# A change to a kernel

A Trainium2 kernel in Tile. Each change is traced through the code before it is run; then its result is given, and at the end why.

## The inputs

From the reference program:

~~~python
kernel_name = 'mk_macaron_d4_jaxref_r8_278f67'
~~~

The reference program's inputs, by name, type and shape:

~~~text
L0_attn_x: float32 [1, 2048, 128]
L0_attn_Wq: float32 [128, 1024]
L0_attn_Wk: float32 [128, 256]
L0_attn_Wv: float32 [128, 256]
L0_attn_Wconv: float32 [1536, 4]
L0_attn_Wa: float32 [128, 16]
L0_attn_Walpha: float32 [128, 16]
L0_attn_Wb: float32 [128, 4]
L0_attn_A_log: float32 [16]
L0_attn_dt_bias: float32 [16]
L0_attn_norm_w: float32 [64]
L0_attn_Wo: float32 [1024, 128]
L0_ffn_router_w: float32 [8, 128]
L0_ffn_router_b: float32 [8]
L0_ffn_expert_w: float32 [8, 128, 128]
L0_ffn_expert_b: float32 [8, 128]
L1_attn_W_in: float32 [128, 384]
L1_attn_b_in: float32 [384]
L1_attn_W_out: float32 [128, 128]
L1_attn_b_out: float32 [128]
L1_ffn_rw1: float32 [128, 128]
L1_ffn_rb1: float32 [128]
L1_ffn_rw2: float32 [128, 8]
L1_ffn_rb2: float32 [8]
L1_ffn_we1: float32 [8, 128, 512]
L1_ffn_be1: float32 [8, 512]
L1_ffn_we2: float32 [8, 512, 128]
L1_ffn_be2: float32 [8, 128]
L2_attn_guidance_trajectories: float32 [64, 128]
L2_ffn_router_gate: float32 [8, 128]
L2_ffn_w_gate: float32 [8, 512, 128]
L2_ffn_router_up: float32 [8, 128]
L2_ffn_w_up: float32 [8, 512, 128]
L2_ffn_router_down: float32 [8, 512]
L2_ffn_w_down: float32 [8, 128, 512]
L3_attn_a: float32 [128]
L3_attn_b: float32 [128]
L3_attn_w_out: float32 [128, 128]
L3_attn_b_out: float32 [128]
L3_ffn_router_w: float32 [128, 16]
L3_ffn_wg_r: float32 [16, 128, 32]
L3_ffn_wu_r: float32 [16, 128, 32]
L3_ffn_wd_r: float32 [16, 32, 128]
L3_ffn_wg_s: float32 [2, 128, 64]
L3_ffn_wu_s: float32 [2, 128, 64]
L3_ffn_wd_s: float32 [2, 64, 128]
~~~

## The kernel

This version passes the check below. Parts that the changes do not touch are left out, as marked.

~~~python
# ... lines 1 to 3 stand in the diff
import concourse.tile as tile
from concourse import bass_utils, mybir
from concourse._compat import with_exitstack
F32 = mybir.dt.float32
BF16 = mybir.dt.bfloat16
AF = mybir.ActivationFunctionType
ALU = mybir.AluOpType
AX = mybir.AxisListType
PSUM = bass.MemoryType.PSUM
DRAM = bass.MemoryType.DRAM
P = 128
T = 2048
NT = T // P
BLK = 512
NB = T // BLK
BIG = 3.0e38
# ... lines 20 to 22 left out
class Net:
    def __init__(self, ctx, tc, ins):
# ... lines 25 to 27 left out
        self.x = self.keep("x", [P, T])
        for b in range(NB):
            nc.sync.dma_start(self.x[:, blk(b)], ins["xT"][:, blk(b)])
        c = self.load("c128", [P, C_END])
        self.vec = self.load("vec", [P, V_END])
        self.row = self.keep("row", [P, R_END])
# ... lines 34 to 39 left out
        self.ident_bf = self.half("ident_bf", self.ident)
        with self.tc.tile_pool(name="sel", bufs=1) as pool:
            for name in ("sel8", "sel16"):
                sel = self.load(name, list(_SHAPES[name]), pool, tag="sel")
                setattr(self, name, self.half(f"{name}_bf", sel, P))
        self.avg = self.keep("avg", [P, P])
        nc.vector.memset(self.avg, 1.0 / P)
        self.center = self.keep("center", [P, P])
        self.quarter = self.keep("quarter", [P, 4, P])
# ... lines 49 to 52 left out
        self.eps = self.keep("eps", [P, 2])
        nc.vector.memset(self.eps[:, 0:1], 1e-5)
        nc.vector.memset(self.eps[:, 1:2], 1e-6)
    def keep(self, name, shape):
        return self.cpool.tile(shape, F32, tag=name, name=name)
    def half(self, name, src, rows=None, pool=None):
        n = src.shape[0]
        t = (pool or self.cpool).tile([rows or n] + list(src.shape[1:]), BF16, tag=name, name=name)
# ... lines 61 to 70 left out
    def layernorm(self, pool):
        nc, tc = self.nc, self.tc
        xn = pool.tile([P, T], F32, tag="xn", name="xn")
        with tc.tile_pool(name="ln_s", bufs=2) as sp, tc.tile_pool(
            name="ln_p", bufs=3, space=PSUM
        ) as pp:
            var = pp.tile([P, BLK], F32, tag="var", name="ln_var", bufs=1)
            for b in range(NB):
                mean = pp.tile([P, BLK], F32, tag="bc", name="ln_mean")
                nc.tensor.matmul(mean, lhsT=self.avg, rhs=self.x[:, blk(b)], start=True, stop=True)
                nc.vector.tensor_tensor(xn[:, blk(b)], self.x[:, blk(b)], mean, ALU.subtract)
                sq = sp.tile([P, BLK], F32, tag="sq", name="ln_sq")
                nc.scalar.activation(sq, xn[:, blk(b)], AF.Square)
# ... lines 84 to 90 left out
            for b in range(NB):
                rb = pp.tile([P, BLK], F32, tag="bc", name="ln_rb")
# ... lines 93 to 96 left out
    def norm(self, sp, bank, b, xn=None, temp=None, wait=1):
        nc = self.nc
        ps = bank("ln_c")
        nc.tensor.matmul(ps, lhsT=self.center, rhs=self.x[:, blk(b)], start=True, stop=True)
        sq = sp.tile([P, BLK], F32, tag="sq", name="ln_sq") if temp is None else temp("ln_sq")
        nc.scalar.activation(sq, ps, AF.Square)
        if xn is None:
            xn = sp.tile([P, BLK], F32, tag="xn", name="ln_xn")
        nc.scalar.copy(xn, ps)
        yield 3
        var = bank("ln_var")[:, 0:P]
        std = sp.tile([P, P], F32, tag="std", name="ln_std")
        for i in range(4):
            nc.tensor.matmul(
                var[32 * i : 32 * i + 32],
                lhsT=self.avg[:, 0:32],
                rhs=sq[:, i * P : (i + 1) * P],
                start=True,
                stop=True,
            )
        nc.scalar.activation(std, var, AF.Sqrt, bias=self.eps[:, 0:1])
        yield 4
        nc.vector.reciprocal(std, std)
        yield wait
        rb = bank("ln_rb")
        for i in range(4):
            nc.tensor.matmul(
                rb[:, i * P : (i + 1) * P], lhsT=self.quarter[:, i, :], rhs=std, start=True, stop=True
            )
        yield 2
        nc.vector.tensor_tensor(xn, xn, rb, ALU.mult)
        yield 1
        return xn
    def first_of_max(self, sp, l, E, k, oh=None):
# ... lines 131 to 143 left out
    def weights(self, sp, l, E, mode):
# ... lines 145 to 152 left out
        if mode != "top1":
# ... lines 154 to 156 left out
            _, oh2 = self.first_of_max(sp, l2, E, 2)
# ... lines 158 to 177 left out
    def rows_in_parts(self, sp, bank, cmb, rows):
# ... lines 179 to 193 left out
        ct = rows(3 * n, BF16)
# ... lines 195 to 200 left out
        ps = bank("rt_cf_ps")
# ... lines 202 to 205 left out
        d = dp.tile([16, BLK], F32, tag="ct", name="rt_cd", bufs=4)[0:n]
# ... lines 207 to 209 left out
    def logits(self, sp, bank, src, w, E, bias=None):
        nc = self.nc
        n = w.shape[1]
        ps = bank("rt_lg")[:, 0 : 4 * n]
# ... lines 214 to 223 left out
    def biases(self, y, b3, ct, first=False):
# ... lines 225 to 242 left out
def blk(b):
    return slice(b * BLK, (b + 1) * BLK)
# ... lines 245 to 248 left out
class Flow:
    def __init__(self, net, ctx, large, temps=5, works=0, small=2, mids=None, wides=None):
        self.net, self.temps, self.works, self.small = net, temps, works, small
        self.mids, self.wides = mids, wides
        self.sp = ctx.enter_context(net.tc.tile_pool(name="f_s", bufs=small))
        self.pp = ctx.enter_context(net.tc.tile_pool(name="f_p", bufs=2, space=PSUM))
        self.large = large
        self.kp = ctx.enter_context(net.tc.tile_pool(name="f_r", bufs=1))
        self.dp = ctx.enter_context(net.tc.tile_pool(name="f_d", bufs=1, space=DRAM))
# ... lines 258 to 269 left out
    def temp(self, name):
        return (self.wides or self.sp).tile([P, BLK], F32, tag="t", name=name, bufs=self.temps)
    def work(self, name):
        if not self.works:
            return self.temp(name)
        return self.sp.tile([P, BLK], F32, tag="j", name=name, bufs=self.works)
    def wide(self, name):
        return (self.wides or self.sp).tile([P, 4, BLK], F32, tag="wide", name=name, bufs=self.large)
    def mid(self, name):
        return self.mids.tile([P, 4, BLK], F32, tag="mid", name=name)
    def h(self, name):
        return self.pp.tile([P, BLK], F32, tag="h", name=name, bufs=3)
    def y(self, name):
        return self.pp.tile([P, BLK], F32, tag="y", name=name, bufs=1)
    def bank(self, name):
        return self.pp.tile([P, BLK], F32, tag="sm", name=name, bufs=self.small)
    def bank2(self, name):
        return self.pp.tile([P, 2 * BLK], BF16, tag="sm", name=name, bufs=self.small)
    def norm(self, b, xn=None, temp=None, wait=1):
        return self.net.norm(self.sp, self.bank, b, xn, temp, wait)
# ... lines 290 to 301 left out
    def spread(self, sel, ct):
        cb = self.pp.tile([P, BLK], F32, tag="cb", name="cb", bufs=4 - self.small)
        self.net.nc.tensor.matmul(cb, lhsT=sel, rhs=ct, start=True, stop=True)
        return cb
    def run(self, steps):
        steps[0].head()
        for step, after in zip(steps, steps[1:] + [None]):
            if after is not None:
                after.head()
            step.body()
class Step:
    def __init__(self, head, body):
        made = []
        self.head = lambda: made.append(whole(head()))
        self.body = lambda: whole(body(made[0]))
class Weave:
    def __init__(self, slack, beside):
        self.slack, self.beside = slack, beside
        self.clock, self.active, self.waiting = 0, [], []
        self.done, self.made, self.late = set(), {}, None
        self.requests = []
    def job(self, name, after, parts, slack=None):
# ... lines 324 to 335 left out
    def pump(self):
        for each in list(self.waiting):
            count = sum(job[3] is None for job in self.active)
            if each[1] <= self.done and (each[3] is not None or count < self.beside):
                self.waiting.remove(each)
# ... lines 341 to 344 left out
        while self.requests and self.requests[0][1] in self.done and self.requests[0][2]():
            name, _, _, bring = self.requests.pop(0)
            bring()
            self.done.add(name)
    def finish(self, needs):
        while not needs <= self.done:
# ... lines 351 to 354 left out
            mine = [each for each in self.waiting if each[0] in needs]
            if mine and mine[0][1] <= self.done:
                self.waiting.remove(mine[0])
# ... lines 358 to 372 left out
    def run(self, bodies):
        for name, needs, body in bodies:
            self.finish(set(needs))
            parts, count = body(), 0
            for more in parts:
                self.clock += 1
                count += 1
                if more == "late":
                    self.late = name, parts
                    break
                if count == 2 and self.late is not None:
                    self.end_late()
                self.pump()
            else:
                self.done.add(name)
        if self.late is not None:
            self.end_late()
def moe_top1(net, fl, w):
    nc = net.nc
    def head(b):
        xn = yield from fl.norm(b)
        src = lambda i: xn[:, i * P : (i + 1) * P]
        l = yield from fl.logits(src, w["rw0"], 8, net.row[:, R_RB0 : R_RB0 + 8])
        return xn, (yield from fl.router(l, 8, "top1"))
    def body(b, made):
        xn, ct = made
        y = fl.y("f0_y")
        for e in range(8):
            cb = fl.spread(net.sel8[:, e, :], ct)
            xs = fl.temp("f0_xs")
            nc.vector.tensor_tensor(xs, xn, cb, ALU.mult)
            nc.tensor.matmul(y, lhsT=w["w0"][:, e, :], rhs=xs, start=e == 0, stop=False)
            yield
        net.biases(y, w["eb0"], ct)
        net.add_to_x(b, y, 0.5)
    return [Step(lambda b=b: head(b), lambda made, b=b: body(b, made)) for b in range(NB)]
def gated_attention(net, w):
    nc, tc = net.nc, net.tc
    with ExitStack() as ctx:
        kp = ctx.enter_context(tc.tile_pool(name="ga_k", bufs=1))
        xn = net.layernorm(kp)
        pp = ctx.enter_context(tc.tile_pool(name="ga_p", bufs=2, space=PSUM))
        def half(name, src, rows=None):
            return net.half(f"ga_{name}", src, rows, kp)
        with tc.tile_pool(name="ga_c", bufs=1) as cp:
# ... lines 418 to 421 left out
        sp = ctx.enter_context(tc.tile_pool(name="ga_s", bufs=2))
# ... lines 423 to 434 left out
        for each in diags:
            for d in each:
                nc.gpsimd.memset(d.rearrange("p b c d -> p (b c d)"), 0.0)
        def temp(name):
            return sp.tile([P, BLK], F32, tag="t", name=name, bufs=5)
        def bank(name):
            return pp.tile([P, BLK], F32, tag="pj", name=name)
        def rows_of(parts, n, name):
# ... lines 443 to 446 left out
        def small(tag, n):
# ... lines 448 to 571 left out
        def chunk(b, i, p, made):
# ... lines 573 to 622 left out
            if not last:
# ... lines 624 to 649 left out
                for h in range(2):
                    part = slice(64 * h, 64 * h + 64)
# ... lines 652 to 657 left out
            for step in range(3):
                s_ps = pp.tile([P, 2, BLK], F32, tag="ds", name="ga_s")
                for h in range(2):
                    part = slice(64 * h, 64 * h + 64)
# ... lines 662 to 751 left out
        made = [{} for _ in range(NB)]
        for _ in prepare(0, made[0]):
            pass
        for b in range(NB):
            todo = [chunk(b, i, p, made[b]) for i in range(4) for p in range(2)]
            beside = [output(b - 1, made[b - 1])] if b else []
            beside += [prepare(b + 1, made[b + 1])] if b + 1 < NB else []
            beside = (step for each in beside for step in each)
            active = []
            while todo or active:
                if todo and len(active) < 4:
                    active.append(todo.pop(0))
                active = [s for s in active if next(s, active) is not active]
# ... lines 765 to 768 left out
        for _ in output(NB - 1, made[NB - 1]):
            pass
def moe_silu(net, fl, w):
# ... lines 772 to 781 left out
    def body(b, xn, weights):
# ... lines 783 to 785 left out
        def first(e, c):
            if c == 0:
                hs[e] = fl.wide("f1_h")
# ... lines 789 to 793 left out
        def weigh(e, c, cb):
            nc.vector.tensor_tensor(hs[e][:, c, :], hs[e][:, c, :], cb, ALU.mult)
# ... lines 796 to 808 left out
        cb = spread(0)
        for c in range(4):
            weigh(0, c, cb)
        for e in range(1, 9):
            if e < 8:
                cb = spread(e)
            for c in range(4):
                if e < 8:
                    first(e, c)
                    weigh(e, c, cb)
# ... lines 819 to 821 left out
        t = fl.temp("f1_t")
# ... lines 823 to 825 left out
def silu_steps(net, fl, w, more):
    routed, products = moe_silu(net, fl, w)
    def head(b):
        xn = yield from fl.norm(b)
        return xn, (yield from routed(xn, fl.router))
    def body(b, made):
        xn, ct = made
        spread = lambda e: fl.spread(net.sel8[:, e, :], ct)
        beside = more.get(b, iter(()))
        for _ in products(b, xn, lambda: (spread, lambda y: net.biases(y, w["be2"], ct, True))):
            next(beside, None)
            yield
        for _ in beside:
            pass
    return [Step(lambda b=b: head(b), lambda made, b=b: body(b, made)) for b in range(NB)]
class Slots:
    PARTS = ((0, 1), (2,), (3,))
    def __init__(self, net, w, ctx):
        nc, tc = net.nc, net.tc
        self.net, self.w = net, w
        kp = self.kp = ctx.enter_context(tc.tile_pool(name="s_k", bufs=1))
        dp = self.dp = ctx.enter_context(tc.tile_pool(name="s_d", bufs=1, space=DRAM))
        keep = lambda name, shape, dtype=F32: kp.tile(shape, dtype, tag=name, name=f"s_{name}")
        parts = range(len(self.PARTS))
        self.part = {b: k for k, blocks in enumerate(self.PARTS) for b in blocks}
        self.many = [4 * len(blocks) for blocks in self.PARTS]
        self.tiles = [2 * n + 7 for n in self.many]
        w["be2f"] = keep("be2f", [8, P])
        nc.sync.dma_start(w["be2f"], net.ins["be2"][0:8])
        self.run = {}
        for n in set(self.many):
            self.run[n] = keep(f"run{n}", [P, 8, n])
            nc.vector.memset(self.run[n], 1.0)
            nc.vector.memset(self.run[n][:, :, 0:1], 0.0)
        one = keep("one", [P, 24])
        nc.vector.memset(one, 1.0)
        self.one = one
        self.number = keep("number", [P, 24])
        nc.vector.tensor_tensor_scan(self.number, one, one, -1.0, ALU.mult, ALU.add)
        self.full = keep("full", [P, 8])
        nc.vector.tensor_scalar(self.full, self.number[:, 0:8], float(P), None, ALU.mult)
        many, U32 = self.many, mybir.dt.uint32
        self.oh = [keep(f"oh{k}", [P, 2, many[k], 8]) for k in parts]
        self.cmb = [keep(f"cmb{k}", [P, many[k], 8]) for k in parts]
        self.share = [keep(f"share{k}", [P, 2, many[k]]) for k in parts]
        self.slot = [keep(f"slot{k}", [P, 2 * many[k]], U32) for k in parts]
        self.expert = [keep(f"expert{k}", [P, 24], U32) for k in parts]
# ... lines 873 to 887 stand in the diff
        first = 4 * self.PARTS[k].index(b)
        at = slice(first, first + 4)
        xn = yield from net.norm(sp, bank, b, temp("s_xn"), temp, 3)
        xb = net.x[:, blk(b)]
        nc.vector.scalar_tensor_tensor(xb, xn, 0.5, xb, ALU.mult, ALU.add)
        ps = bank("s_r_ps")
        nc.tensor.matmul(ps, lhsT=w["rw1"], rhs=xn, start=True, stop=True)
        r = temp("s_r")
        nc.scalar.activation(r, ps, AF.Silu, bias=net.col(V_RB1))
        ps = bank("s_t_ps")
        for i in range(4):
            nc.tensor.transpose(ps[:, i * P : (i + 1) * P], xn[:, i * P : (i + 1) * P], net.ident)
        xt = self.rows_of[b] = held("s_xt")
        nc.scalar.copy(xt, ps)
        yield 3
        src = lambda i: r[:, i * P : (i + 1) * P]
        l = yield from net.logits(sp, bank, src, w["rw2"], 8, net.row[:, R_RB2 : R_RB2 + 8])
# ... lines 905 to 908 left out
        mx, _ = net.first_of_max(sp, l, 8, 1, oh1)
# ... lines 910 to 914 left out
        nc.vector.scalar_tensor_tensor(l2, oh1, -BIG, l, ALU.mult, ALU.add)
# ... lines 916 to 931 left out
    def sort(self, k, bank, temp):
        nc, net, n = self.net.nc, self.net, self.many[k]
        oh = self.oh[k]
        space = temp("s_sort")
        m, total, before = (space[:, i * n * 8 : (i + 1) * n * 8] for i in range(3))
# ... lines 937 to 941 left out
        tiles = lambda a: a.rearrange("p (t e) -> p t e", e=8)
        experts = lambda a: a.rearrange("p (e t) -> p e t", e=8)
        nc.vector.tensor_tensor(tiles(m), oh[:, 0], oh[:, 1], ALU.add)
        yield 1
        ps = bank("s_c_ps")
# ... lines 947 to 952 left out
        nc.vector.tensor_tensor_scan(
            before, self.run[n].rearrange("p e t -> p (e t)"), total, 0.0, ALU.mult, ALU.add
        )
        nc.vector.tensor_tensor(
            over_full,
            experts(before)[:, :, n - 1 : n].to_broadcast([P, 8, 8]),
            self.full.unsqueeze(1).to_broadcast([P, 8, 8]),
# ... lines 960 to 968 left out
        nc.vector.tensor_tensor(
            tiles(total), ps[:, 0 : n * 8].rearrange("p (t e) -> p t e", e=8), before.rearrange("p (e t) -> p t e", e=8), ALU.add
        )
        yield 1
        for j in range(2):
            nc.vector.tensor_tensor(tiles(m), tiles(total), oh[:, j], ALU.mult)
            nc.vector.tensor_reduce(place[:, j, :], tiles(m), AX.X, ALU.add)
        slot = self.slot[k]
        nc.vector.tensor_copy(slot, place.rearrange("p j t -> p (j t)"))
        for t in range(n):
            rows = self.rows_of[self.PARTS[k][t // 4]][:, t % 4 * P : (t % 4 + 1) * P]
            for j in range(2):
                at = slot[:, j * n + t : j * n + t + 1]
                nc.gpsimd.indirect_dma_start(self.xd[k], bass.IndirectOffsetOnAxis(at, 0), rows, None)
        yield 1
        nc.vector.tensor_tensor(
            past, over(self.number, 8), end.unsqueeze(1).to_broadcast([P, 24, 8]), ALU.is_ge
        )
        nc.vector.tensor_reduce(which, past, AX.X, ALU.add)
        nc.vector.tensor_scalar(self.expert[k], which, 7.0, None, ALU.min)
        yield 1
# ... lines 990 to 998 stand in the diff
                at[:, 0:n].rearrange("p (s d) -> p s d", d=P),
# ... lines 1000 to 1017 stand in the diff
                    yield
        if k == len(self.PARTS) - 1:
# ... lines 1020 to 1030 stand in the diff
        two = lambda s: self.wide[1][:, (before + s) % 4, :]
        between = lambda s: self.wide[2][:, (before + s) % 4, :]
        turned, sums, experts = {}, {}, {}
        ET = mybir.EngineType
        def fetch(s, place, engine, copy, at):
            if s >= m:
                return
            if (engine, s // 4) not in experts:
                _, experts[engine, s // 4] = nc.values_load_multi_w_load_instructions(
                    self.expert[k][0:1, s - s % 4 : s - s % 4 + 4],
                    engines=(engine,),
                    skip_runtime_bounds_check_because="counts are at least 0 and have been cut at 7",
                )
            e = experts[engine, s // 4][s % 4]
            copy(place(s), w["we"][:, bass.ds(e, 1), at].rearrange("p e c -> p (e c)"))
        fetch1 = lambda s: fetch(s, one, ET.DVE, nc.vector.tensor_copy, slice(0, 516))
        fetch2 = lambda s: fetch(s, two, ET.Activation, nc.scalar.copy, slice(516, 1028))
        def turn(g):
# ... lines 1049 to 1055 stand in the diff
            nc.scalar.copy(turned[g][:, 0:n], ps[:, 0:n])
        def first(s):
            ps = fl.h("s_h_ps")
            x = turned[s // 4][:, s % 4 * P : (s % 4 + 1) * P]
            for c in range(4):
                at = slice(c * P, (c + 1) * P)
                nc.tensor.matmul(
                    ps[:, at], lhsT=one(s)[:, 4 + c * P : 4 + (c + 1) * P], rhs=x, start=True, stop=True
# ... lines 1064 to 1068 left out
        def second(s):
# ... lines 1070 to 1077 left out
            if s == groups[g][-1]:
                n = len(groups[g]) * P
                ys = fl.temp("s_ys")
                nc.scalar.copy(ys[:, 0:n], sums.pop(g)[:, 0:n])
                nc.sync.dma_start(
                    self.yd[k][4 * g * P : 4 * g * P + n].rearrange("(s p) d -> p s d", p=P),
# ... lines 1084 to 1090 left out
        for s in range(m + 2):
            if s < m:
                if s % 4 == 2:
                    turn(s // 4 + 1)
                first(s)
                fetch1(s + 2)
            yield s < m
            if s > 1:
# ... lines 1099 to 1108 stand in the diff
                nc.gpsimd.indirect_dma_start(
                    got[j][:, i * P : (i + 1) * P], None, self.yd[k], bass.IndirectOffsetOnAxis(at, 0)
                )
# ... lines 1112 to 1120 stand in the diff
            nc.vector.tensor_tensor(by_tile(got[j]), by_tile(got[j]), over(share, P), ALU.mult)
        nc.vector.tensor_tensor(got[0], got[0], got[1], ALU.add)
        yield 3
        ps = fl.bank("s_y_ps")
        nc.tensor.matmul(ps, lhsT=self.w["be2f"], rhs=ct, start=True, stop=False)
        for i in range(4):
            at = slice(i * P, (i + 1) * P)
            nc.tensor.matmul(ps[:, at], lhsT=got[0][:, at], rhs=net.ident, start=False, stop=i == 3)
        yield 2
        xb = net.x[:, blk(b)]
        nc.vector.tensor_tensor(xb, ps, xb, ALU.add)
# ... lines 1132 to 1138 stand in the diff
        self.units = [(g, b) for g in range(2) for b in range(NB)]
        self.units += [(2, 0), (2, 1), (3, 0), (3, 1), (2, 2), (3, 2), (2, 3), (3, 3)]
        self.fresh = [u for u in range(15) if self.units[u + 1][0] > max(g for g, _ in self.units[: u + 1])]
# ... lines 1142 to 1147 stand in the diff
        self.dr = slots.dp.tile([NB, 16, BLK], F32, tag="dr", name="fa_dr")
        self.one = kp.tile([3, BLK], BF16, tag="one", name="fa_one")
        nc.gpsimd.memset(self.one, 1.0)
        self.zero = kp.tile([3, BLK], BF16, tag="zero", name="fa_zero")
        nc.gpsimd.memset(self.zero, 0.0)
        w.update(Weights(net, kp, ["wqk", "wv1"]))
        o = kp.tile([P, NB - 1, BLK], F32, tag="o", name="fa_o")
        self.heads_of = [o[:, b, :] for b in range(NB - 1)]
        self.heads_of.append(slots.kp.tile([P, BLK], F32, tag="o3", name="fa_o3"))
        self.xn = kp.tile([P, T], F32, tag="xn", name="fa_xn")
        self.stacks, self.values_of, self.shifted, self.max_of = {}, {}, {}, {}
        self.late, self.late_max = [], None
        self.tiles = self.first_pass()
    def narrow(self, name):
        return self.pp.tile([P, BLK], F32, tag=self.tag, name=name, bufs=self.banks)
    def project(self, b, bank, sp, temp):
        nc, net, w = self.net.nc, self.net, self.w
        def product(s):
            ps = bank("fa_qk_ps")
            nc.tensor.matmul(ps, lhsT=w["wqk"][:, s, :], rhs=self.xn[:, blk(b)], start=True, stop=True)
            return ps
        def split(f, name):
            parts = sp.tile([P, 3, BLK], BF16, tag="fa_parts", name=name)
            split3(nc, parts, f, temp("fa_f_r"))
            return parts
        def store(d, src):
            nc.sync.dma_start(d.rearrange("i p t -> p i t"), src)
        k_ps = product(1)
        yield 1
        f = temp("fa_f")
        nc.scalar.activation(f, k_ps, AF.Identity, bias=net.col(V_BK))
        q_ps = product(0)
        yield 2
        parts = split(f, "fa_parts")
        store(self.kd[b][:, 0:32], parts[0:32])
        self.load_keys(0, b)
        store(self.kd[b][:, 32:P], parts[32:P])
        yield 1
        f = temp("fa_f")
        nc.vector.tensor_scalar(f, q_ps, net.col(V_BQ), 8.0**-0.5, ALU.add, ALU.mult)
        parts = split(f, "fa_parts")
        for g in range(4):
            store(self.qd[b][g], parts[32 * g : 32 * g + 32])
        if b < 2:
            self.load_queries(0, b)
        yield 1
    def in_front(self, fl):
        self.pp, self.tag, self.banks = fl.pp, "sm", 2
        self.first_values = self.values(0)
        def all_of(b):
# ... lines 1198 to 1213 stand in the diff
            ks = self.ep.tile([self.KS, NB, 4, BLK], BF16, tag="ks", name="fa_ks")
            self.stacks[g] = ks
            nc.sync.dma_start(
                ks[self.K : self.KS].rearrange("p b h t -> p (b h) t"),
                self.one.unsqueeze(1).to_broadcast([3, 4 * NB, BLK]),
            )
        ks = self.stacks[g]
        for j in range(3):
            rows = self.kd[b][j, 32 * g : 32 * g + 32].rearrange("(f h) t -> f (h t)", h=4)
            nc.sync.dma_start(
                ks[24 * j : 24 * j + 24, b].rearrange("p h t -> p (h t)"),
                rows.unsqueeze(0).to_broadcast([3, 8, 4 * BLK]),
            )
    def load_queries(self, g, b):
        nc, K = self.net.nc, self.K
        qs = self.ep.tile([self.KS, 4, BLK], BF16, tag="qs", name="fa_qs", bufs=5)
        self.shifted[g, b] = qs
        rows = self.qd[b][g].rearrange("i (f h) t -> (i f) (h t)", h=4)
        nc.sync.dma_start(
            qs[0:K].rearrange("p h t -> p (h t)"), rows.unsqueeze(0).to_broadcast([3, 24, 4 * BLK])
        )
        nc.sync.dma_start(qs[K : self.KS], self.zero.unsqueeze(1).to_broadcast([3, 4, BLK]))
    def values(self, g):
        nc, net = self.net.nc, self.net
        v = self.ep.tile([P, NT, P], F32, tag="v", name="fa_v")
        self.values_of[g] = v
        for b in range(NB):
# ... lines 1241 to 1250 left out
            nc.vector.tensor_tensor(
                v[:, 4 * b : 4 * b + 4, :], ps, bv.unsqueeze(1).to_broadcast([P, 4, P]), ALU.add
            )
            yield
    def tile(self, u, k):
        nc = self.net.nc
        g, b = self.units[u]
        if k == 0:
            self.max_of[u] = self.ep.tile([P, 4, 4, NB], F32, tag="mx", name="fa_mx", bufs=3)
        mx, qs, ks = self.max_of[u], self.shifted[g, b], self.stacks[g]
        c, h, i = k // 16, k // 4 % 4, k % 4
        s1 = self.narrow("fa_s1")
        nc.tensor.matmul(
            s1, lhsT=qs[:, h, i * P : (i + 1) * P], rhs=ks[:, c, h, :], start=True, stop=True
        )
        nc.vector.tensor_reduce(mx[:, h, i, c : c + 1], s1, AX.X, ALU.max)
        if k == 63:
            nm = self.ep.tile([P, 16], F32, tag="nm", name="fa_nm")
            nc.vector.tensor_reduce(
                nm, self.max_of.pop(u).rearrange("p h i c -> p (h i) c"), AX.X, ALU.max, negate=True
            )
            self.late_max = self.shift(qs, nm)
    def shift(self, qs, nm):
        nc, K = self.net.nc, self.K
        ps = self.narrow("fa_m_ps")[0:16, 0:P]
        nc.tensor.transpose(ps, nm, self.net.ident)
        yield
        sh = self.ep.tile([16, 3, P], BF16, tag="sh", name="fa_sh")
        split3(nc, sh, ps, self.ep.tile([16, P], F32, tag="sh_r", name="fa_sh_r"))
        for j in range(3):
            nc.sync.dma_start(
                qs[K + j : K + j + 1].rearrange("o h (i c) -> o (h i) c", c=P), sh[:, j, :]
# ... lines 1283 to 1291 stand in the diff
            self.tile(u, k)
            since += 1
            if k == 63:
                since = 0
            if since in (3, 6) and self.late_max is not None:
                next(self.late_max)
# ... lines 1298 to 1310 stand in the diff
            pass
    def weighted(self, g, b):
        nc = self.net.nc
        ks, qs, v = self.stacks[g], self.shifted.pop((g, b)), self.values_of[g]
        av = self.pp.tile([P, BLK], F32, tag="av", name="fa_av")
        def sums(n, exs):
            for j in range(4):
                at = slice(32 * j, 32 * j + 32)
# ... lines 1319 to 1321 left out
        for n in range(NT):
            exs = []
            for half in range(2):
                yield half + 1
                s2 = self.pp.tile([P, 2, BLK], F32, tag="w", name="fa_s2", bufs=2)
                for j in range(2):
                    h = 2 * half + j
                    nc.tensor.matmul(
                        s2[:, j, :],
                        lhsT=ks[:, n // 4, h, n % 4 * P : (n % 4 + 1) * P],
                        rhs=qs[:, h, :],
# ... lines 1333 to 1341 left out
        def gather():
            avs = self.temp("fa_avs")
            nc.scalar.copy(avs, av)
# ... lines 1345 to 1350 left out
    def flush(self):
        for each in self.late:
            each()
        self.late.clear()
    def temp(self, name):
        return self.sp.tile([P, BLK], F32, tag="t", name=name, bufs=4)
    def output(self, b, sp, bank, temp):
        nc, net = self.net.nc, self.net
# ... lines 1359 to 1364 left out
        den = temp("fa_den")
        nc.sync.dma_start(den, self.dr[b].unsqueeze(1).to_broadcast([16, 8, BLK]))
# ... lines 1367 to 1372 left out
        xb = net.x[:, blk(b)]
        nc.vector.scalar_tensor_tensor(xb, y, net.col(V_BO), xb, ALU.add, ALU.add)
        yield 1
    def run(self):
        tc = self.net.tc
        with ExitStack() as ctx:
            self.sp = ctx.enter_context(tc.tile_pool(name="fa_s", bufs=2))
            self.pp = ctx.enter_context(tc.tile_pool(name="fa_p", bufs=1, space=PSUM))
            self.tag, self.banks = "n", 3
            with tc.manual_schedule(engines={mybir.EngineType.PE, mybir.EngineType.DVE}):
                def last_block():
                    b = NB - 1
                    yield from self.net.norm(self.sp, self.narrow, b, self.xn[:, blk(b)])
                    yield from self.project(b, self.narrow, self.sp, self.temp)
                for tiles in last_block():
                    for _ in range(tiles):
                        next(self.tiles)
                next(self.first_values)
                while self.late_max is None:
                    next(self.tiles)
                for _ in range(14):
                    next(self.tiles)
                clock, active, ended = 0, [], None
                for g, b in self.units:
                    for step, tiles in enumerate(self.weighted(g, b)):
                        for _ in range(tiles):
                            next(self.tiles, None)
                        clock += 1
                        if ended is not None and step == 4:
                            active.append([clock, self.behind(ended)])
                        for each in list(active):
                            if clock >= each[0]:
                                more = next(each[1], None)
                                if more is None:
                                    active.remove(each)
                                else:
                                    each[0] = clock + more + 1
                    ended = b if g == 3 else None
                self.flush()
                for _, each in active:
                    whole(each)
    def behind(self, b):
        yield from self.output(b, self.sp, self.narrow, self.temp)
        temp = lambda name: self.sp.tile([P, BLK], F32, tag="st", name=name, bufs=2)
        held = lambda name: self.sp.tile([P, BLK], F32, tag="sx", name=name, bufs=2)
# ... lines 1418 to 1420 left out
class Behind:
    def __init__(self, net, fl, w, ctx, out, slots, fa, late):
        nc = net.nc
        self.net, self.fl, self.w, self.out = net, fl, w, out
        self.slots, self.fa, self.late = slots, fa, late
        kp = self.kp = ctx.enter_context(net.tc.tile_pool(name="f_k", bufs=1))
# ... lines 1427 to 1429 left out
        self.before = kp.tile([P, P + 1], F32, tag="before", name="g_before")
# ... lines 1431 to 1433 left out
        self.places = None
    def constants(self):
        nc, net, gt = self.net.nc, self.net, self.w["gt"]
# ... lines 1437 to 1447 left out
        ps = self.fl.bank("g_gu_ps")
# ... lines 1449 to 1451 left out
    def norm(self, b, xn=None):
        fl = self.fl
        if xn is None:
            xn = fl.sp.tile([P, BLK], F32, tag="xn", name="ln_xn", bufs=3)
        return fl.norm(b, xn, fl.work, 3)
    def run(self):
        fl = self.fl
        weave = self.weave = Weave(2, 2)
        order = [("slots", 0, k) for k in range(3)]
# ... lines 1461 to 1471 left out
        keep = [each for each in order if each[0] not in ("down", "slots") and each[:2] != ("glu", 1)]
# ... lines 1473 to 1502 left out
        ET = mybir.EngineType
        with self.net.tc.manual_schedule(engines={ET.PE, ET.DVE, ET.Activation, ET.Pool}):
            weave.run(bodies)
    def request(self, what, name, after, first):
        _, k, b = name
# ... lines 1508 to 1512 left out
        for half in range(2):
# ... lines 1514 to 1516 left out
    def in_slots(self, weave):
        fl, slots = self.fl, self.slots
        held = lambda name: fl.sp.tile([P, BLK], F32, tag="xn", name=name, bufs=3)
        weave.job(("loaded", 0, 0), [], lambda: slots.load(0, fl))
        weave.job("output", [("loaded", 0, 0)], lambda: self.fa.output(NB - 1, fl.sp, fl.bank, fl.work), 0)
        def load(*names):
            tiles = {name: self.late.tile(list(_SHAPES[name]), F32, tag=name, name=name) for name in names}
# ... lines 1524 to 1531 left out
        route = lambda: slots.route(3, fl.sp, fl.bank, fl.work, held)
        weave.job(("route", 0, 3), ["output"], route, 0)
        weave.job(("loaded", 0, 1), ["output"], lambda: slots.load(1, fl), 0)
        sort = lambda: slots.sort(2, fl.bank, fl.work)
# ... lines 1536 to 1543 left out
    def in_head(self, b):
        fl = self.fl
        xn = yield from self.norm(b)
        l = yield from fl.logits(lambda i: xn[:, i * P : (i + 1) * P], self.w["rgu2"], 8)
        ct, d = yield from fl.stored(l, 8, "top2")
# ... lines 1549 to 1551 left out
        xn = self.weave.made["head", k, b][0]
        for xs in self.halves[what, k, b]:
# ... lines 1554 to 1556 left out
    def inner(self, k, b):
        nc, fl, w, weave = self.net.nc, self.fl, self.w, self.weave
        mid = self.mids[k, b] = fl.mid("f2_mid")
# ... lines 1560 to 1581 left out
    def down_head(self, k, b):
        nc, net, fl, mid = self.net.nc, self.net, self.fl, self.mids[k, b]
        ps = fl.bank("f2_lt_ps")
# ... lines 1585 to 1591 left out
        ps = fl.bank("f2_l_ps")
# ... lines 1593 to 1601 left out
    def down(self, k, b):
        nc, fl, weave = self.net.nc, self.fl, self.weave
        mid, halves, xb = self.mids[k, b], self.halves["mid", k, b], self.net.x[:, blk(b)]
# ... lines 1605 to 1620 left out
    def guided(self, b):
        nc, net, fl, gt, last = self.net.nc, self.net, self.fl, self.w["gt"], self.last
        by_tile = lambda a: a.rearrange("p (i d) -> p i d", i=4)
        small = lambda tag: fl.sp.tile([P, 4], F32, tag=f"g_{tag}", name=f"g_{tag}", bufs=1)
# ... lines 1625 to 1632 left out
        xn = yield from self.norm(b, self.fl.work("ln_xt"))
# ... lines 1634 to 1641 left out
        ps = fl.bank("g_d_ps")
# ... lines 1643 to 1737 left out
    def glu_head(self, k, b):
        fl, xn = self.fl, self.weave.made["last", k, b]
        l = yield from fl.logits(lambda i: xn[:, i * P : (i + 1) * P], self.w["rw3"], 16)
        def rows(n, _):
            if (k, b) < (0, 2):
                return fl.rows(n, BF16)
            if self.places is None:
                self.places = fl.mids.tile([P, 8, BLK], BF16, tag="mid", name="f3_ct")
# ... lines 1746 to 1748 left out
    def glu(self, k, b):
        nc, net, fl, w = self.net.nc, self.net, self.fl, self.w
        xn = self.weave.made["last", k, b]
        self.weave.beside, self.weave.slack = 3, 0
        y = fl.y("f3_y")
        queue, plain = [], []
        def weigh():
            c, h = plain.pop(0)
            cb = fl.spread(net.sel16[:, c, :], self.weave.made["routed", k, b])
            nc.vector.tensor_tensor(h, h, cb, ALU.mult)
# ... lines 1759 to 1762 left out
        for c in (4, 0, 1, 2, 3):
# ... lines 1764 to 1766 left out
            h = fl.temp("f3_h")
# ... lines 1768 to 1773 left out
            if c == 3:
                self.weave.finish({("routed", k, b)})
            yield
            for _ in range(2 if c < 3 else 4):
                if not plain or ("routed", k, b) not in self.weave.done:
                    break
                weigh()
                while len(queue) > (1 if plain else 2):
# ... lines 1782 to 1788 left out
        if k:
            nc.sync.dma_start(self.out[:, blk(b)], net.x[:, blk(b)])
    def scan_input(self, b):
        yield 1
        return (yield from self.norm(b, self.fl.work("ln_xt")))
    def scan(self, b):
        nc, net, fl, xn = self.net.nc, self.net, self.fl, self.weave.made["scanned", 0, b]
        bx = fl.work("ss_bx")
        nc.vector.tensor_scalar(bx, xn, net.col(V_B), None, ALU.mult)
        y = fl.work("ss_y")
        start = self.scanned if b else 0.0
        nc.vector.tensor_tensor_scan(y, self.rate.to_broadcast([P, BLK]), bx, start, ALU.mult, ALU.add)
# ... lines 1801 to 1805 left out
        xb = net.x[:, blk(b)]
        nc.vector.scalar_tensor_tensor(xb, o, net.col(V_B3), xb, ALU.add, ALU.add)
_SHAPES = {
# ... lines 1809 to 1817 left out
class Weights(dict):
    def __init__(self, net, pool, names):
        super().__init__()
        self.net, self.pool = net, pool
        for name in names:
            self[name] = net.load(name, list(_SHAPES[name]), pool)
    def parts(self, names):
        with self.net.tc.tile_pool(name="w_parts", bufs=2) as pool:
# ... lines 1826 to 1833 left out
def macaron_kernel(ctx: ExitStack, tc: tile.TileContext, ins, out):
    nc = tc.nc
    net = Net(ctx, tc, ins)
    w = Weights(net, net.cpool, ["rw0"])
    w.parts(["eb0", "be2"])
    with tc.tile_pool(name="w_l0", bufs=1) as wp:
        w.update(Weights(net, wp, ["w0", "wz", "wq", "wk", "wv", "wo"]))
        with ExitStack() as c:
            fl = Flow(net, c, 1)
            fl.run(moe_top1(net, fl, w))
        gated_attention(net, w)
    small = ctx.enter_context(tc.tile_pool(name="w_small", bufs=1))
# ... lines 1846 to 1859 stand in the diff
        wides = c.enter_context(tc.tile_pool(name="f_w", bufs=1))
        late = c.enter_context(tc.tile_pool(name="w_late", bufs=1))
        Behind(net, Flow(net, c, 4, 5, 6, 3, mids, wides), w, c, out, slots, fa, late).run()
def _constants():
    f = np.float32
    i = np.arange(P)
    c = np.zeros((P, C_END), f)
# ... lines 1867 to 1874 left out
    half = i // 64
    for k in range(2):
        at = C_SA + 32 * k
        c[:, at : at + 32] = (np.arange(32)[None, :] == 2 * k + half[:, None]) / 64
# ... lines 1879 to 1882 left out
    selo = (r == 4 * (k % 4) + 2 * (k // 4) + half).astype(f)
    selk = (r[:4] == 2 * k[:, :2] + half).astype(f)
# ... lines 1885 to 1892 left out
def _head_pad(a):
    lead = a.shape[:-1]
    out = np.zeros(lead + (4, 4, 32), a.dtype)
    out[..., 0:8] = a.reshape(lead + (4, 4, 8))
    return out.reshape(lead + (4, P))
def _layout(t):
# ... lines 1899 to 1927 left out
    rd2 = np.zeros((P, 4, 32), np.float32)
# ... lines 1929 to 1984 left out
~~~

## The check

Each version is built for the chip and then run in the instruction-level simulator with its race detector on. The run must end, and the outputs must be finite and agree with the reference within bounds. A version can fail by a data race, a semaphore race, a deadlock, NaN or inf, wrong values, a read of memory that it has not written, or a refusal by the build. The simulator fills memory that was never written with NaN and refuses most reads of bytes that still belong to an earlier tile. Tile gives a tile its slot at its first write; tiles of one tag take their slots in the order in which the code first writes them, while other ready work may be reordered; a deadlock over slots is found when the kernel is built.

## Change 1, to the kernel above

~~~diff
--- before.py
+++ after.py
@@ -1,3 +1,4 @@
+import copy
 from contextlib import ExitStack
 import numpy as np
 import concourse.bass as bass
@@ -873,15 +874,22 @@
         self.xd = [dp.tile([self.tiles[k] * P, P], F32, tag=f"x{k}", name=f"s_xd{k}") for k in parts]
         self.yd = [dp.tile([self.tiles[k] * P, P], F32, tag=f"y{k}", name=f"s_yd{k}") for k in parts]
         self.rows_of = {}
-        self.clear()
+        self.zeros = self.net.keep("zeros", [P, 64])
+        nc.vector.tensor_scalar(self.zeros, self.net.x[:, 0:64], -BIG, None, ALU.is_lt)
     def clear(self):
-        zeros = self.net.keep("zeros", [P, 64])
-        self.net.nc.vector.tensor_scalar(zeros, self.net.x[:, 0:64], -BIG, None, ALU.is_lt)
         for k, m in enumerate(self.tiles):
             self.net.nc.sync.dma_start(
                 self.xd[k].rearrange("(p k) d -> p (k d)", k=m).rearrange("p (j c) -> p j c", c=64),
-                zeros.unsqueeze(1).to_broadcast([P, 2 * m, 64]),
+                self.zeros.unsqueeze(1).to_broadcast([P, 2 * m, 64]),
             )
+    def for_layer_in_front(self, blocks):
+        other = copy.copy(self)
+        other.PARTS, other.part, other.rows_of = (blocks,), dict.fromkeys(blocks, 0), {}
+        other.many, other.tiles = self.many[0:1], self.tiles[0:1]
+        slots = [self.tiles[0] * P, P]
+        other.xd = [self.dp.tile(slots, F32, tag="xf", name="s_xdf")]
+        other.yd = [self.dp.tile(slots, F32, tag="yf", name="s_ydf")]
+        return other
     def route(self, b, sp, bank, temp, held):
         nc, net, w = self.net.nc, self.net, self.w
         k = self.part[b]
@@ -990,9 +998,11 @@
     def groups(self, k):
         return [range(s, min(s + 4, self.tiles[k])) for s in range(0, self.tiles[k], 4)]
     def load(self, k, fl):
+        places = [fl.mid("s_x") for _ in range(-(-self.tiles[k] // 16))]
+        return self.load_into(k, [p[:, i, :] for p in places for i in range(4)])
+        yield
+    def load_into(self, k, places):
         nc = self.net.nc
-        places = [fl.mid("s_x") for _ in range(-(-self.tiles[k] // 16))]
-        places = [p[:, i, :] for p in places for i in range(4)]
         for at, tiles in zip(places, self.groups(k)):
             n = len(tiles) * P
             nc.sync.dma_start(
@@ -1000,18 +1010,17 @@
                 self.xd[k][tiles[0] * P : tiles[0] * P + n].rearrange("(s p) d -> p s d", p=P),
             )
         return places
-        yield
     def body(self, k, behind):
         fl, done = behind.fl, behind.weave.done
         if k == 0:
             behind.free -= 3
             self.wide = [fl.wide("s_w") for _ in range(3)]
-            self.ahead = self.part_of(0, behind)
+            self.ahead = self.part_of(0, fl, behind.weave.made["loaded", 0, 0])
             next(self.ahead)
         mine, m = self.ahead, self.tiles[k]
         for s in range(m + 2):
             if s == m and ("loaded", 0, k + 1) in done:
-                self.ahead = self.part_of(k + 1, behind)
+                self.ahead = self.part_of(k + 1, fl, behind.weave.made["loaded", 0, k + 1])
                 next(self.ahead)
             for _ in range(2):
                 if next(mine):
@@ -1020,11 +1029,10 @@
             behind.free += 3
         elif self.ahead is mine:
             behind.weave.finish({("loaded", 0, k + 1)})
-            self.ahead = self.part_of(k + 1, behind)
+            self.ahead = self.part_of(k + 1, fl, behind.weave.made["loaded", 0, k + 1])
             next(self.ahead)
-    def part_of(self, k, behind):
-        nc, net, fl, w = self.net.nc, self.net, behind.fl, self.w
-        xs = behind.weave.made["loaded", 0, k]
+    def part_of(self, k, fl, xs):
+        nc, net, w = self.net.nc, self.net, self.w
         groups, m, before = self.groups(k), self.tiles[k], sum(self.tiles[:k])
         flat = self.wide[0].rearrange("p a b -> p (a b)")
         one = lambda s: flat[:, (before + s) % 3 * 516 : ((before + s) % 3 + 1) * 516]
@@ -1049,7 +1057,7 @@
             if g >= len(groups):
                 return
             n = len(groups[g]) * P
-            ps = fl.pp.tile([P, BLK], F32, tag="cb", name="s_x_ps", bufs=1)
+            ps = fl.pp.tile([P, BLK], F32, tag="cb", name="s_x_ps", bufs=4 - fl.small)
             for i in range(len(groups[g])):
                 nc.tensor.transpose(ps[:, i * P : (i + 1) * P], xs[g][:, i * P : (i + 1) * P], net.ident)
             turned[g] = fl.temp("s_xf")
@@ -1099,10 +1107,11 @@
                 second(s - 2)
             fetch2(s + 1)
             yield s > 1
-    def combine(self, b, fl):
+    def combine(self, b, fl, places=None, wait=14):
         nc, net, k = self.net.nc, self.net, self.part[b]
         n, first = self.many[k], 4 * self.PARTS[k].index(b)
-        got = [fl.work(f"s_g{j}") for j in range(2)]
+        places = places or [fl.work(f"s_g{j}") for j in range(3)]
+        got = places[0:2]
         for i in range(4):
             for j in range(2):
                 at = self.slot[k][:, j * n + first + i : j * n + first + i + 1]
@@ -1112,9 +1121,9 @@
         ps = fl.bank("s_cf_ps")
         for i in range(4):
             nc.tensor.transpose(ps[0:8, i * P : (i + 1) * P], self.cmb[k][:, first + i, :], net.ident)
-        ct = fl.work("s_ct")[0:8]
+        ct = places[2][0:8]
         nc.scalar.copy(ct, ps[0:8])
-        yield 14
+        yield wait
         by_tile = lambda a: a.rearrange("p (i d) -> p i d", i=4)
         for j in range(2):
             share = self.share[k][:, j, first : first + 4]
@@ -1132,7 +1141,6 @@
         yield 1
 class FullAttention:
     K, KS = 72, 75
-    BETWEEN = 16
     def __init__(self, net, w, ctx, slots):
         nc, tc = net.nc, net.tc
         self.net, self.w, self.slots = net, w, slots
@@ -1142,6 +1150,11 @@
         dp = ctx.enter_context(tc.tile_pool(name="fa_d", bufs=1, space=DRAM))
         self.kp = kp = ctx.enter_context(tc.tile_pool(name="fa_k", bufs=1))
         self.ep = ctx.enter_context(tc.tile_pool(name="fa_e", bufs=2))
+        self.lent = [
+            self.ep.tile([P, n, BLK], F32, tag=tag, name=f"fa_lent{n}") for tag, n in (("ks", 8), ("v", 4))
+        ]
+        for t in self.lent:
+            nc.gpsimd.memset(t[:, 0, 0:1], 0.0)
         self.qd = [dp.tile([4, 3, 32, BLK], BF16, name=f"fa_qd{b}") for b in range(NB)]
         self.kd = [dp.tile([3, P, BLK], BF16, name=f"fa_kd{b}") for b in range(NB)]
         self.dd = slots.dp.tile([NB, 16, BLK], F32, tag="dd", name="fa_dd")
@@ -1198,16 +1211,40 @@
             yield from self.project(b, fl.h, fl.sp, fl.temp)
             next(self.first_values)
             yield
-        def beside():
-            yield from fl.norm(2, self.xn[:, blk(2)])
-            yield from all_of(2)
-            for _ in range(48):
-                next(self.tiles)
-                yield
-        steps = [
+        return [
             Step(lambda b=b: fl.norm(b, self.xn[:, blk(b)]), lambda _, b=b: all_of(b)) for b in range(2)
         ]
-        return steps, beside()
+    def routes_in_front(self, fl, slots):
+        def held(name):
+            return self.ep.tile([P, 2 * BLK], F32, tag="qs", name=name, bufs=5)[:, 0:BLK]
+        for b in (2, 3):
+            yield from slots.route(b, fl.sp, fl.bank, fl.temp, held)
+        yield from slots.sort(0, fl.bank, fl.temp)
+    def sorted_in_front(self, fl, slots):
+        self.tag, self.banks = "cb", 2
+        slots.wide = [fl.wide("s_w"), fl.wide("s_w"), self.lent[1]]
+        xs = slots.load_into(0, [self.lent[0][:, i, :] for i in range(8)])
+        for _ in slots.part_of(0, fl, xs):
+            pass
+        def block(b):
+            got = fl.wide("s_g")
+            yield from slots.combine(b, fl, [got[:, i, :] for i in range(3)], 26)
+            if b == 2:
+                yield from fl.norm(b, self.xn[:, blk(b)])
+                yield from self.project(b, fl.h, fl.sp, fl.temp)
+                next(self.first_values)
+        clock, active = 0, [[0, block(2)], [0, block(3)]]
+        while active:
+            for each in list(active):
+                if clock >= each[0]:
+                    more = next(each[1], None)
+                    if more is None:
+                        active.remove(each)
+                    else:
+                        each[0] = clock + more + 1
+            if clock < 64:
+                next(self.tiles)
+            clock += 1
     def load_keys(self, g, b):
         nc = self.net.nc
         if b == 0:
@@ -1283,9 +1320,8 @@
             )
         yield
     def first_pass(self):
-        units, split = self.units, self.BETWEEN
-        order = [(0, k) for k in range(48)] + [(1, k) for k in range(split)]
-        order += [(0, k) for k in range(48, 64)] + [(1, k) for k in range(split, 64)]
+        units = self.units
+        order = [(u, 32 * half + k) for half in range(2) for u in range(2) for k in range(32)]
         order += [(u, k) for u in range(2, len(units)) for k in range(64)]
         since, more = 0, iter(())
         for u, k in order:
@@ -1298,13 +1334,13 @@
             if u in self.fresh:
                 if k == 0:
                     more = self.values(units[u + 1][0])
-                if k in (40, 46, 52, 58):
+                if k in (50, 54, 58, 62):
                     next(more)
-            if u > 0 and k in (24, 28, 32, 36) and u + 1 < len(units):
+            if u > 0 and k in (24, 28, 32, 36, 40) and u + 1 < len(units):
                 g, b = units[u + 1]
-                if u in self.fresh:
+                if u in self.fresh and k < 40:
                     self.load_keys(g, (k - 24) // 4)
-                if k == 24:
+                if k == (24 if u > 1 else 40):
                     self.load_queries(g, b)
             yield
         for _ in self.late_max:
@@ -1846,14 +1882,20 @@
     w.update(Weights(net, small, ["rw1", "rw2", "we"]))
     w.update(Weights(net, small, ["wout1", "rgu2", "rd2", "gt"]))
     slots = Slots(net, w, ctx)
+    slots.clear()
+    front = slots.for_layer_in_front((2, 3))
+    front.clear()
     with ExitStack() as outer:
         fa = FullAttention(net, w, outer, slots)
         with ExitStack() as c:
             w.update(Weights(net, c.enter_context(tc.tile_pool(name="w_f0", bufs=1)), ["w0"]))
             fl = Flow(net, c, 2)
-            p, beside = fa.in_front(fl)
-            a = silu_steps(net, fl, w, {NB - 1: beside})
-            fl.run(moe_top1(net, fl, w) + [a[0], a[1], p[0], p[1], a[2], a[3]])
+            f, p = moe_top1(net, fl, w), fa.in_front(fl)
+            a = silu_steps(net, fl, w, {0: fa.routes_in_front(fl, front)})
+            fl.run([f[2], f[3], f[0], f[1], a[0], a[1], p[0], p[1]])
+            ET = mybir.EngineType
+            with tc.manual_schedule(engines={ET.PE, ET.DVE, ET.Activation, ET.Pool}):
+                fa.sorted_in_front(fl, front)
         fa.run()
     with ExitStack() as c:
         mids = c.enter_context(tc.tile_pool(name="f_m", bufs=2))
~~~

### Trace

1. Hunks in order.
- `import copy` is added.
- `Slots.__init__` keeps `self.zeros`. `clear()` becomes a separate call, and `for_layer_in_front` makes a shallow copy with its own `xd`, `yd` (DRAM tags xf, yf), PARTS, part, rows_of, many and tiles.
- `load` splits into `load` and `load_into`.
- `part_of` takes `fl, xs`, and `s_x_ps` gets `bufs=4 - fl.small` of tag cb.
- `combine` takes `places, wait`.
- `BETWEEN` goes. `lent` tiles take tags ks and v.
- `routes_in_front` and `sorted_in_front` are new.
- `first_pass` changes its order and the load and value trips.
- `macaron_kernel` runs f2, f3, f0, f1, a0, a1, p0, p1, then the sorted part.

2. Names. `fetch(s, place, engine, copy, at)` shadows the module only inside itself, while `copy.copy(self)` stands in another method. `load` still holds a `yield` after its `return`, so it remains a generator whose return value is the list, and `load_into` has lost its yield and returns at once. The job result `behind.weave.made["loaded", 0, k]` is what `part_of` read before.

3. The copy's indices. `many = [8,4,4]` and `tiles = [23,15,15]`, so the front has many [8] and tiles [23]. `part` is {2:0, 3:0}, and `PARTS[0].index(3)` is 1, so `first` is 4. In `sort`, t = 0..7 picks `PARTS[0][t // 4]`, which is 2 or 3, both filled in the copy's own `rows_of` by `route`. The shared `oh[0]`, `slot[0]` and `expert[0]` have the sizes for n = 8. The later real route overwrites them, and Tile orders that after the front's reads.

4. Is `xf` zeroed before rows are scattered and read? `front.clear()` writes all 23·128 rows: [P, 2·23, 64] is 2944 floats per partition, equal to 23·128. `self.zeros` is written in `__init__` before the copy. The scatter and `load_into` follow on the same DRAM tile.

5. Lent sizes. ks is 4·4·512·2 = 16384 bytes, and lent[0] is 8·512·4 = 16384. v is 16·128·4 = 8192, and lent[1] is 4·512·4 = 8192. qs is 4·512·2 = 4096, and `held` is 1024·4 = 4096. No tag grows. lent[0] gives 8 places for 6 groups. The last group writes 384 columns and `turn` reads three blocks of 128, so nothing unwritten is read.

6. Lent slots. ks has two: lent[0] by the memset, then ks(0) in p0. ks(1) comes at u = 3, after `part_of` is over. v goes the same way. qs has five: two `held`, then (0,0) and (0,1), then (0,2). (0,3) needs a `held` tile back, and those end with the scatter in `sort`. No wait points at later work here.

7. Order of layers. `Flow.run` heads the next step before the body of the present one. a0.head() runs before f1.body(), and block 0 was finished by f0.body() one trip earlier. a1.head() follows f1.body(). The routes run beside a0.body(), when blocks 2 and 3 have long been through f2 and f3. Any remainder is drained by `for _ in beside`. The bodies of a2 and a3 are replaced by `combine` on blocks 2 and 3. The reference's formula is in lines left out, but both paths use the same dict w, and `route` adds 0.5·xn as it does for the later layer.

8. PSUM. Flow with small = 2 has h 3, y 1, sm 2, cb 2, which makes 8 banks. `sorted_in_front` sets tag cb with banks 2, agreeing with `4 - fl.small`. For Behind, small = 3 gives 1, the old number.

9. Do the two interleaved blocks run out of sm? Both start at clock 0 and yield 26, so both resume at 27. `s_cf_ps` is copied before that yield. At 27 each yields 3, to 31. At 31 both take `s_y_ps`: two live of two. At 34 both are read, with no other sm request between, since tiles use cb. At 36 block 3 ends and block 2 begins its norm. The banks suffice.

10. Wide tiles: large = 2. `s_w` twice, then `s_g` twice. `part_of` has been run to its end before either `s_g` is written, so both slots come free from earlier instructions. wide[0] needs 3·516 = 1548 of 2048 columns. `ct = places[2][0:8]` lies in the third 512 of `s_g`. Only three of its four places are used.

11. How many tiles does the sorted part issue? Block 2 resumes at 36, 40, 45, 47, 50, 52, 54, 57, 59, 61 and ends at 61. The loop then leaves after clock 61, so 62 tiles are issued and not 64. Does that misalign anything? Indices 0..31 are (0,0..31) and 32..63 are (1,0..31): keys of blocks 0 and 1 only, loaded in p0 and p1. `last_block` yields 11 + 5 = 16, indices 62..77, reaching (0,45), c = 2. Block 2's keys were loaded at clock 57. `while self.late_max is None` then runs to index 95 wherever it began, so the shortfall vanishes. c = 3 begins at index 80, after `last_block`.

12. Queries and shift. After index 95 `since` is 0, and indices 98 and 101 advance `late_max`. The 14 extra tiles are 96..109. (1,40) is index 104 and loads units[2], whose `qd[2]` was stored in the sorted part. Unit 2 begins at 128. `k < 40` keeps `load_keys` to four trips. `first_values` is advanced by p0, p1, block 2 and `run`: four.

13. Being further ahead: weighted(0) now starts at index 110, before at 94. Could v(3) be written while v(1) is still wanted? fresh is [3, 7, 9], so v(3) is first written at 9·64+50 = 626. If a unit draws 64 tiles (the printed `half + 1` gives 48, and lines in the loop are left out), weighted(8) starts at 110+512 = 622, four tiles earlier. Before it was 616 against 606. The old k = 40 would now have fallen inside weighted(7); the shift to 50 clears it. How long `self.late` holds the last sums is in lines left out. ks(3) at index 600 waits for weighted(7), but it is a DMA outside the manual engines and is needed only at 640.

14. qs: at 64u+24 the weighted unit is u−2, so four or five tiles are live of five. mx: u = 0 and 1 live, three slots.

15. Temps: route holds xn, sq and r; sort holds one; `part_of` uses the count of five that Behind also has. `combine` in Behind still takes three `work` tiles. Engine legality is unchanged: Pool touches only SBUF and DRAM, in keeping with the Trainium skill's statement on PSUM that GpSimd cannot touch it.

16. Weighing: no printed line shows a fault. The riskiest new access is the v tag at unit 9, closed as far as shown by `if k in (50, 54, 58, 62)`; after it come the lent tiles, closed by `part_of` being exhausted before later groups are loaded. The forecast is a pass, with a slot deadlock around v as the likeliest alternative.

Verdict before the run: it passes the check (chance of passing: 73 in 100).

### Result

The version passed the check. It also gave the right result on a Trainium2 chip.

## Why change 1 passed

A near version deadlocked:

~~~text
DeadlockException: Deadlock detected!
Tile fa_ks_10754 (needed by I-10755, InstDMACopy from kernel.py::1251) is waiting for a slot of tag 'ks' of pool 'fa_e' (bufs=2); all of that tag's slots are held by fa_ks_8030, fa_ks_9833.
Tile fa_qs_11675 (needed by I-11676, InstDMACopy from kernel.py::1267) is waiting for a slot of tag 'qs' of pool 'fa_e' (bufs=5); all of that tag's slots are held by fa_qs_10313, fa_qs_10759, fa_qs_11234, fa_qs_9392, fa_qs_9838.
Tile fa_v_10875 (needed by I-10881, InstTensorTensor from kernel.py::1286) is waiting for a slot of tag 'v' of pool 'fa_e' (bufs=2); all of that tag's slots are held by fa_v_8151, fa_v_9954.
[cut]
~~~

From that version to this one:

~~~diff
--- before.py
+++ after.py
@@ -1151,4 +1151,9 @@
         self.kp = kp = ctx.enter_context(tc.tile_pool(name="fa_k", bufs=1))
         self.ep = ctx.enter_context(tc.tile_pool(name="fa_e", bufs=2))
+        self.lent = [
+            self.ep.tile([P, n, BLK], F32, tag=tag, name=f"fa_lent{n}") for tag, n in (("ks", 8), ("v", 4))
+        ]
+        for t in self.lent:
+            nc.gpsimd.memset(t[:, 0, 0:1], 0.0)
         self.qd = [dp.tile([4, 3, 32, BLK], BF16, name=f"fa_qd{b}") for b in range(NB)]
         self.kd = [dp.tile([3, P, BLK], BF16, name=f"fa_kd{b}") for b in range(NB)]
@@ -1202,7 +1207,4 @@
     def in_front(self, fl):
         self.pp, self.tag, self.banks = fl.pp, "sm", 2
-        self.lent = [
-            self.ep.tile([P, n, BLK], F32, tag=tag, name=f"fa_lent{n}") for tag, n in (("ks", 8), ("v", 4))
-        ]
         self.first_values = self.values(0)
         def all_of(b):
@@ -1333,5 +1335,5 @@
                 if k == 0:
                     more = self.values(units[u + 1][0])
-                if k in (40, 46, 52, 58):
+                if k in (50, 54, 58, 62):
                     next(more)
             if u > 0 and k in (24, 28, 32, 36, 40) and u + 1 < len(units):
~~~

The tightest place is `values(3)` against the two slots of tag `v`. Group 3's values go into the slot of group 1, which is free only when `weighted` unit 7 has done its last reads. Inside `fa.run()` PE and DVE are in `manual_schedule`, so both stay in written order: if the `tensor_tensor` filling v(3) is written before those reads, it waits for a slot that only later work on the same engines can free.

The new tile order starts unit 0 of `weighted` at tile 110 instead of 94. If a unit draws 64 tiles (part of the loop is left out), unit 8 begins at 622. `if k in (50, 54, 58, 62)` puts the first v(3) write at tile 626; the near version's `(40, 46, 52, 58)` puts it at 616, inside unit 7.

The near message fits: `fa_v_10875`, needed by an `InstTensorTensor`, waits while two earlier v tiles hold the tag. The `ks` and `qs` waits are likely its followers, being DMAs held up by the same stalled readers.

No lent tile is named among the holders, so moving `self.lent` likely did not decide it; the two edits apart are not run. The rule comes from the code's manual order and the message.

The trace in hindsight. The forecast was right. Step 13 decided it: 110 + 8·64 = 622 against 9·64 + 50 = 626, where k = 40 gives 616; the old order gave 606 against 616. It also named the cause of the near version's deadlock before that was shown. Its 64 tiles per unit rested on left-out lines, since the printed `yield half + 1` gives 16·3 = 48; the near run's deadlock supports the larger draw. Step 13 also left open how long `self.late` holds the last sums; the pass settles that it is short enough here. Step 7's formula for the layer rested on left-out lines too, and the pass settles it. Step 11's 62 tiles, its 16 for `last_block` and index 95 recount correctly.

To carry over. When a change shifts how far one manually ordered stream runs ahead of another, recompute the index of each first write into a two-slot tag and compare it with the index at which the old holder's last reader is written.
